# Tile 6's second-layer sums, row product and dense tower moved earlier within the last tile's units

A Trainium2 kernel in raw Bass, reviewed for correctness before it was run.

## The reference

~~~python
import numpy as np
import jax
import jax.numpy as jnp
def _softmax(x, axis=-1):
    return jax.nn.softmax(x, axis=axis)
def _gelu(x):
    return jax.nn.gelu(x, approximate=True)
def _silu(x):
    return jax.nn.silu(x)
def _sigmoid(x):
    return jax.nn.sigmoid(x)
def _layernorm(x, axis=-1, eps=1e-05):
    m = jnp.mean(x, axis=axis, keepdims=True)
    v = jnp.var(x, axis=axis, keepdims=True)
    return (x - m) / jnp.sqrt(v + eps)
def _scatter_add(tgt, idx, src, axis=0):
    return tgt.at[idx].add(src)
def _segment_sum(src, seg, n):
    return jax.ops.segment_sum(src, seg, n)
kernel_name = 'mk_dlrm_tower_d1_rec_r8_a10dfa'
def setup_inputs(seed: int=0):
    np.random.seed(seed)
    _w = jnp.asarray
    def _rec_inputs():
        import jax
        import jax.numpy as jnp
        _tk = jax.random.key(seed)
        dense_ctx = jax.random.normal(jax.random.fold_in(_tk, 190), (1024, 16), jnp.float32)
        ids = jnp.stack([jax.random.randint(jax.random.fold_in(_tk, 200 + f), (1024,), 0, v, jnp.int32) for f, v in enumerate([12500, 125000, 125000, 12500, 1250, 125000, 1250, 1000, 1000, 12500, 1000, 1000, 12500, 1250, 1000, 1250, 1000, 125000, 1250, 1250, 125000, 1000, 125000, 1250, 1000, 12500, 1000, 1250, 1250, 1250, 1250, 125000])], axis=1)
        tbl_0 = 0.05 * jax.random.normal(jax.random.fold_in(_tk, 500 + 0), (12500, 32), jnp.float32)
        tbl_1 = 0.05 * jax.random.normal(jax.random.fold_in(_tk, 500 + 1), (125000, 32), jnp.float32)
        tbl_2 = 0.05 * jax.random.normal(jax.random.fold_in(_tk, 500 + 2), (125000, 32), jnp.float32)
        tbl_3 = 0.05 * jax.random.normal(jax.random.fold_in(_tk, 500 + 3), (12500, 32), jnp.float32)
        tbl_4 = 0.05 * jax.random.normal(jax.random.fold_in(_tk, 500 + 4), (1250, 32), jnp.float32)
        tbl_5 = 0.05 * jax.random.normal(jax.random.fold_in(_tk, 500 + 5), (125000, 32), jnp.float32)
        tbl_6 = 0.05 * jax.random.normal(jax.random.fold_in(_tk, 500 + 6), (1250, 32), jnp.float32)
        tbl_7 = 0.05 * jax.random.normal(jax.random.fold_in(_tk, 500 + 7), (1000, 32), jnp.float32)
        tbl_8 = 0.05 * jax.random.normal(jax.random.fold_in(_tk, 500 + 8), (1000, 32), jnp.float32)
        tbl_9 = 0.05 * jax.random.normal(jax.random.fold_in(_tk, 500 + 9), (12500, 32), jnp.float32)
        tbl_10 = 0.05 * jax.random.normal(jax.random.fold_in(_tk, 500 + 10), (1000, 32), jnp.float32)
        tbl_11 = 0.05 * jax.random.normal(jax.random.fold_in(_tk, 500 + 11), (1000, 32), jnp.float32)
        tbl_12 = 0.05 * jax.random.normal(jax.random.fold_in(_tk, 500 + 12), (12500, 32), jnp.float32)
        tbl_13 = 0.05 * jax.random.normal(jax.random.fold_in(_tk, 500 + 13), (1250, 32), jnp.float32)
        tbl_14 = 0.05 * jax.random.normal(jax.random.fold_in(_tk, 500 + 14), (1000, 32), jnp.float32)
        tbl_15 = 0.05 * jax.random.normal(jax.random.fold_in(_tk, 500 + 15), (1250, 32), jnp.float32)
        tbl_16 = 0.05 * jax.random.normal(jax.random.fold_in(_tk, 500 + 16), (1000, 32), jnp.float32)
        tbl_17 = 0.05 * jax.random.normal(jax.random.fold_in(_tk, 500 + 17), (125000, 32), jnp.float32)
        tbl_18 = 0.05 * jax.random.normal(jax.random.fold_in(_tk, 500 + 18), (1250, 32), jnp.float32)
        tbl_19 = 0.05 * jax.random.normal(jax.random.fold_in(_tk, 500 + 19), (1250, 32), jnp.float32)
        tbl_20 = 0.05 * jax.random.normal(jax.random.fold_in(_tk, 500 + 20), (125000, 32), jnp.float32)
        tbl_21 = 0.05 * jax.random.normal(jax.random.fold_in(_tk, 500 + 21), (1000, 32), jnp.float32)
        tbl_22 = 0.05 * jax.random.normal(jax.random.fold_in(_tk, 500 + 22), (125000, 32), jnp.float32)
        tbl_23 = 0.05 * jax.random.normal(jax.random.fold_in(_tk, 500 + 23), (1250, 32), jnp.float32)
        tbl_24 = 0.05 * jax.random.normal(jax.random.fold_in(_tk, 500 + 24), (1000, 32), jnp.float32)
        tbl_25 = 0.05 * jax.random.normal(jax.random.fold_in(_tk, 500 + 25), (12500, 32), jnp.float32)
        tbl_26 = 0.05 * jax.random.normal(jax.random.fold_in(_tk, 500 + 26), (1000, 32), jnp.float32)
        tbl_27 = 0.05 * jax.random.normal(jax.random.fold_in(_tk, 500 + 27), (1250, 32), jnp.float32)
        tbl_28 = 0.05 * jax.random.normal(jax.random.fold_in(_tk, 500 + 28), (1250, 32), jnp.float32)
        tbl_29 = 0.05 * jax.random.normal(jax.random.fold_in(_tk, 500 + 29), (1250, 32), jnp.float32)
        tbl_30 = 0.05 * jax.random.normal(jax.random.fold_in(_tk, 500 + 30), (1250, 32), jnp.float32)
        tbl_31 = 0.05 * jax.random.normal(jax.random.fold_in(_tk, 500 + 31), (125000, 32), jnp.float32)
        _rk = jax.random.fold_in(_tk, 7)
        W_top1 = 0.0606339 * jax.random.normal(jax.random.fold_in(_tk, 801), (272, 512), jnp.float32)
        W_top2 = 0.0441942 * jax.random.normal(jax.random.fold_in(_tk, 802), (512, 256), jnp.float32)
        W_top3 = 0.0625 * jax.random.normal(jax.random.fold_in(_tk, 803), (256, 1), jnp.float32)
        b_top1 = jnp.zeros((512,), jnp.float32)
        b_top2 = jnp.zeros((256,), jnp.float32)
        return (dense_ctx, ids, tbl_0, tbl_1, tbl_2, tbl_3, tbl_4, tbl_5, tbl_6, tbl_7, tbl_8, tbl_9, tbl_10, tbl_11, tbl_12, tbl_13, tbl_14, tbl_15, tbl_16, tbl_17, tbl_18, tbl_19, tbl_20, tbl_21, tbl_22, tbl_23, tbl_24, tbl_25, tbl_26, tbl_27, tbl_28, tbl_29, tbl_30, tbl_31, W_top1, b_top1, W_top2, b_top2, W_top3)
    dense_ctx, ids, tbl_0, tbl_1, tbl_2, tbl_3, tbl_4, tbl_5, tbl_6, tbl_7, tbl_8, tbl_9, tbl_10, tbl_11, tbl_12, tbl_13, tbl_14, tbl_15, tbl_16, tbl_17, tbl_18, tbl_19, tbl_20, tbl_21, tbl_22, tbl_23, tbl_24, tbl_25, tbl_26, tbl_27, tbl_28, tbl_29, tbl_30, tbl_31, W_top1, b_top1, W_top2, b_top2, W_top3 = _rec_inputs()
    def _L0_rec_setup():
        import jax, jax.numpy as jnp
        import numpy as np
        B, N, K = (256, 32, 32)
        CIN_SIZE = [128, 128]
        key = jax.random.key(seed)
        k1, k2, k3 = jax.random.split(key, 3)
        inputs = jax.random.normal(k1, (B, N, K), dtype=jnp.float32)
        W0 = jax.random.normal(k2, (N * N, CIN_SIZE[0]), dtype=jnp.float32) * 0.04
        W1 = jax.random.normal(k3, (N * CIN_SIZE[0], CIN_SIZE[1]), dtype=jnp.float32) * 0.02
        return {'inputs': inputs, 'W0': W0, 'W1': W1}
    _L0_rec_all = _L0_rec_setup()
    _L0_rec_in = {k: v for k, v in _L0_rec_all.items() if k in ('W0', 'W1')}
    del _L0_rec_all
    return {'dense_ctx': dense_ctx, 'ids': ids, 'tbl_0': tbl_0, 'tbl_1': tbl_1, 'tbl_2': tbl_2, 'tbl_3': tbl_3, 'tbl_4': tbl_4, 'tbl_5': tbl_5, 'tbl_6': tbl_6, 'tbl_7': tbl_7, 'tbl_8': tbl_8, 'tbl_9': tbl_9, 'tbl_10': tbl_10, 'tbl_11': tbl_11, 'tbl_12': tbl_12, 'tbl_13': tbl_13, 'tbl_14': tbl_14, 'tbl_15': tbl_15, 'tbl_16': tbl_16, 'tbl_17': tbl_17, 'tbl_18': tbl_18, 'tbl_19': tbl_19, 'tbl_20': tbl_20, 'tbl_21': tbl_21, 'tbl_22': tbl_22, 'tbl_23': tbl_23, 'tbl_24': tbl_24, 'tbl_25': tbl_25, 'tbl_26': tbl_26, 'tbl_27': tbl_27, 'tbl_28': tbl_28, 'tbl_29': tbl_29, 'tbl_30': tbl_30, 'tbl_31': tbl_31, 'W_top1': W_top1, 'b_top1': b_top1, 'W_top2': W_top2, 'b_top2': b_top2, 'W_top3': W_top3, 'L0_rec_W0': _L0_rec_in['W0'], 'L0_rec_W1': _L0_rec_in['W1']}
def reference(dense_ctx, ids, tbl_0, tbl_1, tbl_2, tbl_3, tbl_4, tbl_5, tbl_6, tbl_7, tbl_8, tbl_9, tbl_10, tbl_11, tbl_12, tbl_13, tbl_14, tbl_15, tbl_16, tbl_17, tbl_18, tbl_19, tbl_20, tbl_21, tbl_22, tbl_23, tbl_24, tbl_25, tbl_26, tbl_27, tbl_28, tbl_29, tbl_30, tbl_31, W_top1, b_top1, W_top2, b_top2, W_top3, L0_rec_W0, L0_rec_W1):
    import jax
    import jax.numpy as jnp
    def _L0_rec_ref(inputs, W0, W1):
        import jax, jax.numpy as jnp
        import numpy as np
        B, N, K = (256, 32, 32)
        CIN_SIZE = [128, 128]
        b, n, k = inputs.shape
        x = inputs
        res = []
        for W in (W0, W1):
            prev = x.shape[1]
            z = jnp.einsum('bhd,bmd->bhmd', inputs, x).reshape(b, n * prev, k)
            x = jnp.einsum('bpd,pj->bjd', z, W)
            res.append(x)
        out = jnp.sum(jnp.concatenate(res, axis=1), axis=-1)
        return out
    e = jnp.stack([tbl_0[ids[:, 0]], tbl_1[ids[:, 1]], tbl_2[ids[:, 2]], tbl_3[ids[:, 3]], tbl_4[ids[:, 4]], tbl_5[ids[:, 5]], tbl_6[ids[:, 6]], tbl_7[ids[:, 7]], tbl_8[ids[:, 8]], tbl_9[ids[:, 9]], tbl_10[ids[:, 10]], tbl_11[ids[:, 11]], tbl_12[ids[:, 12]], tbl_13[ids[:, 13]], tbl_14[ids[:, 14]], tbl_15[ids[:, 15]], tbl_16[ids[:, 16]], tbl_17[ids[:, 17]], tbl_18[ids[:, 18]], tbl_19[ids[:, 19]], tbl_20[ids[:, 20]], tbl_21[ids[:, 21]], tbl_22[ids[:, 22]], tbl_23[ids[:, 23]], tbl_24[ids[:, 24]], tbl_25[ids[:, 25]], tbl_26[ids[:, 26]], tbl_27[ids[:, 27]], tbl_28[ids[:, 28]], tbl_29[ids[:, 29]], tbl_30[ids[:, 30]], tbl_31[ids[:, 31]]], axis=1)
    z = _L0_rec_ref(e, L0_rec_W0, L0_rec_W1)
    z = z.reshape(z.shape[0], -1)
    h = jnp.concatenate([z, dense_ctx], axis=1)
    h = jnp.maximum(h @ W_top1 + b_top1, 0.0)
    h = jnp.maximum(h @ W_top2 + b_top2, 0.0)
    y = h @ W_top3
    return y
_drawn_inputs = setup_inputs
def setup_inputs(seed=0):
    import zlib
    import numpy as np
    out = dict(_drawn_inputs(seed))
    spreads = {'b_top1': (0.0, 0.1), 'b_top2': (0.0, 0.1)}
    factors = {'tbl_0': 4.61,
     'tbl_1': 4.969,
     'tbl_2': 4.815,
     'tbl_3': 5.208,
     'tbl_4': 4.885,
     'tbl_5': 4.97,
     'tbl_6': 4.971,
     'tbl_7': 5.186,
     'tbl_8': 5.024,
     'tbl_9': 4.932,
     'tbl_10': 4.631,
     'tbl_11': 5.052,
     'tbl_12': 5.215,
     'tbl_13': 4.79,
     'tbl_14': 4.898,
     'tbl_15': 4.766,
     'tbl_16': 5.259,
     'tbl_17': 5.055,
     'tbl_18': 5.463,
     'tbl_19': 5.092,
     'tbl_20': 4.78,
     'tbl_21': 4.988,
     'tbl_22': 5.023,
     'tbl_23': 5.026,
     'tbl_24': 5.037,
     'tbl_25': 4.935,
     'tbl_26': 4.587,
     'tbl_27': 5.153,
     'tbl_28': 5.121,
     'tbl_29': 5.042,
     'tbl_30': 4.735,
     'tbl_31': 4.638,
     'L0_rec_W1': 8.0}
    for name, (base, spread) in spreads.items():
        noise = np.random.default_rng([zlib.crc32(name.encode()), seed]).standard_normal(out[name].shape)
        drawn = base * np.exp(spread * noise) if base else spread * noise
        out[name] = jnp.asarray(drawn.astype(out[name].dtype))
    for name, factor in factors.items():
        out[name] = (out[name] * factor).astype(out[name].dtype)
    return out
~~~

## The kernel before

This version passed the check below.

~~~python
import concourse.bass as bass
from concourse import mybir
from contextlib import ExitStack
import itertools
F32 = mybir.dt.float32
I32 = mybir.dt.int32
ALU = mybir.AluOpType
ACT = mybir.ActivationFunctionType
P = 128
N_FIELDS = 32
DIM = 32
NQ = 4
HALF = 16
SUB = 8
PAIRS = 24
RING = 12
THIRD = 32
MORE = 16
RTC = 2 * P + MORE
RAB = HALF * HALF
ONES = 16
SLOTS = 59
Y1T = 7
def off(s):
    if s < SUB // 2:
        return SUB * (s - 1)
    return PAIRS + 4 if s == SUB // 2 else SUB * (SUB - s - 1) + s
def pair_columns():
    cols = [None] * RTC
    for p in range(4):
        f0 = SUB * p
        for s in range(1, SUB):
            for i in range(SUB - s):
                cols[32 * p + off(s) + i] = (f0 + i, f0 + i + s)
        for i in range(4):
            cols[32 * p + PAIRS + i] = (f0 + i, f0 + i)
            cols[2 * P + 4 * p + i] = (f0 + 4 + i, f0 + 4 + i)
    for X in range(2):
        for i in range(SUB):
            for k in range(SUB):
                cols[P + 64 * X + SUB * i + k] = (HALF * X + i, HALF * X + SUB + k)
    return cols
def dlrm_cin_tower(nc, dense_t, ids, bases, table, w_top1, w_dense, vec_in, w_top2, w0_cols, w0_rows, w1, out):
    F, D, L = N_FIELDS, DIM, P
    B = out.shape[0]
    ND, H1, H2 = dense_t.shape[0], w_top1.shape[2], w_top2.shape[2]
    TILES = B // P
    UNITS = 4
    UG = 8
    GROUPS = 8
    TRIOS = 3
    SLOTS_TILE = UNITS * TRIOS
    TOTAL = TILES * SLOTS_TILE
    ALL = TILES * UNITS
    C33 = F + 1
    C17 = HALF + 1
    EB = NQ * 2 * C17
    N1, N2 = H1 // P, H2 // P
    NZ = 5
    W1P = 8
    KT = 56
    ctx = ExitStack()
    with ctx:
        def sb(name, shape, dt=F32):
            return ctx.enter_context(nc.sbuf_tensor(name, shape, dt))
        def ps(name, shape):
            return ctx.enter_context(nc.psum_tensor(name, shape, F32))
        def sem(name):
            return ctx.enter_context(nc.semaphore(name))
        def view(t, at, dims):
            return bass.AP(t.tensor, t.offset + at, [list(t.ap[0])] + [list(d) for d in dims])
        ident = sb("ident", [P, P])
        idc = sb("idc", [P, TILES, P // NQ], I32)
        base = sb("base", [P, 1], I32)
        rows = sb("rows", [P, TILES, P // NQ], I32)
        sym = sb("sym", [P, RTC + RAB])
        y1w = sb("y1w", [P, Y1T, P])
        wt1 = sb("wt1", [P, 2, H1])
        wt1d = sb("wt1d", [P, H1])
        wt2 = sb("wt2", [P, N1, H2])
        dT = sb("dT", [P, B])
        vec = sb("vec", [P, N1 + 2 * N2])
        wt3 = sb("wt3", [P, N2, P])
        emb = [sb(f"emb{i}", [P, P // NQ, D]) for i in range(2)]
        eT = sb("eT", [P, 4 * GROUPS * RING])
        eblk = [sb(f"eblk{i}", [P, GROUPS, NQ, 2 * C17]) for i in range(2)]
        zP = [sb(f"zP{i}", [P, GROUPS, P]) for i in range(2)]
        zQ = [sb(f"zQ{i}", [P, GROUPS, 2, 64]) for i in range(2)]
        z3 = [sb(f"z3{i}", [P, GROUPS, THIRD]) for i in range(2)]
        TS = [sb(f"TS{i}", [P, SLOTS, P]) for i in range(2)]
        RT = sb("RT", [P, F, RTC])
        RX = sb("RX", [P, F, RAB])
        QC = sb("QC", [P, HALF, P])
        TH = sb("TH", [P, F, THIRD])
        zf = sb("zf", [P, 2, P])
        h1 = sb("h1", [P, N1, P])
        h2 = sb("h2", [P, N2, P])
        y = [sb(f"y{i}", [1, P]) for i in range(2)]
        w1s = TS[1][:, 0:F, :]
        raw = TS[0][:, 0:5, :].rearrange("p a b -> p (a b)")[:, 0:RTC + RAB]
        raw_y1 = TS[0][:, 5:5 + Y1T, :]
        C = RX[:, :, :].rearrange("p h (x l) -> p (h x) l", l=L)
        PA = [ps(f"PA{i}", [P, 512]) for i in range(2)]
        QB = [ps(f"QB{i}", [P, 512]) for i in range(2)]
        T3 = ps("T3", [P, 512])
        ET = ps("ET", [P, 512])
        WA = ps("WA", [P, 512])
        M = ps("M", [P, N1, P])
        const_s = sem("const_s")
        table_loaded = sem("table_loaded")
        ids_loaded = sem("ids_loaded")
        w0_loaded = sem("w0_loaded")
        y1_loaded = sem("y1_loaded")
        w1_loaded = [sem(f"w1_loaded{i}") for i in range(W1P)]
        tower_loaded = sem("tower_loaded")
        rows_made = sem("rows_made")
        zeroed = sem("zeroed")
        ones_set = sem("ones_set")
        tower_zero = sem("tower_zero")
        sym_made = sem("sym_made")
        y1w_made = sem("y1w_made")
        wt3_made = sem("wt3_made")
        gathered = [[sem(f"gathered{i}{j}") for j in range(UNITS)] for i in range(2)]
        rt_made = sem("rt_made")
        rx_made = sem("rx_made")
        rt_kept = sem("rt_kept")
        rx_kept = sem("rx_kept")
        own_first = [sem(f"own_first{i}") for i in range(2)]
        own_added = [sem(f"own_added{i}") for i in range(2)]
        early_first = sem("early_first")
        late_first = sem("late_first")
        added = sem("added")
        c_made = sem("c_made")
        c_kept = sem("c_kept")
        et_made = sem("et_made")
        eblk_made = sem("eblk_made")
        z_made = sem("z_made")
        p_made = sem("p_made")
        p_kept = sem("p_kept")
        q_made = sem("q_made")
        q_kept = sem("q_kept")
        t3_made = sem("t3_made")
        t3_kept = sem("t3_kept")
        t3_also = sem("t3_also")
        y2_made = sem("y2_made")
        y2_kept = sem("y2_kept")
        y1_made = sem("y1_made")
        y1_kept = sem("y1_kept")
        l1_made = sem("l1_made")
        l1_kept = sem("l1_kept")
        l1_also = sem("l1_also")
        l2_made = sem("l2_made")
        l2_kept = sem("l2_kept")
        l2_also = sem("l2_also")
        y_made = sem("y_made")
        y_kept = sem("y_kept")
        y_stored = [sem(f"y_stored{i}") for i in range(2)]
        def wait(eng, s, value):
            if value > 0:
                eng.wait_ge(s, value)
        END = TILES - 1
        CB = KT // 4
        def trio(r):
            return range(3 * r, min(3 * r + 3, GROUPS))
        ACROSS, REST, REST1 = C33, 50, 58
        def slot_of(kt):
            if kt < F:
                return kt + (kt >= HALF)
            return ACROSS + 1 + kt - F if kt < F + HALF else REST + kt - F - HALF
        Y1_SLOTS = (ONES, ACROSS, REST1, REST + 4, REST + 5, REST + 6, REST + 7)
        C_AT = SLOTS_TILE - 4
        C_TO = (0, 3, 6, 10, CB)
        L1_BANKS = (PA[0][:, 0:P], PA[1][:, 0:P], QB[0][:, 0:P], QB[1][:, 0:P])
        L2_BANKS = (T3[:, 0:P], ET[:, 0:P])
        Y2_TO = (0, 19, 38, KT)
        def early(u):
            return u + 1 if len(EARLY_AT) <= u + 1 < UNITS else None
        EARLY_AT = (8, 18)
        FREE, WITH_W1 = 2 * UG, 12
        block = ctx.enter_context(nc.Block())
        @block.sync
        def _(eng):
            eng.dma_start(idc[:, :, :], ids).then_inc(ids_loaded, 16)
            eng.dma_start(base[:, :], bases).then_inc(ids_loaded, 16)
            eng.dma_start(sym[:, :], w0_cols[0]).then_inc(w0_loaded, 16)
            eng.dma_start(raw, w0_cols[1]).then_inc(w0_loaded, 16)
            per = F // W1P
            for i in range(W1P):
                eng.dma_start(w1s[:, per * i:per * i + per, :], w1[:, per * i:per * i + per, :]).then_inc(w1_loaded[i], 16)
            eng.dma_start(y1w[:, :, :], w0_rows[0]).then_inc(y1_loaded, 16)
            eng.dma_start(raw_y1, w0_rows[1]).then_inc(y1_loaded, 16)
            eng.dma_start(wt1[:, :, :], w_top1).then_inc(tower_loaded, 16)
            eng.dma_start(wt2[:, :, :], w_top2).then_inc(tower_loaded, 16)
            eng.dma_start(vec[:, :], vec_in).then_inc(tower_loaded, 16)
            eng.wait_ge(tower_zero, 3)
            eng.dma_start(wt1d[0:ND, :], w_dense).then_inc(tower_loaded, 16)
            eng.dma_start(dT[0:ND, :], dense_t).then_inc(tower_loaded, 16)
            for k in range(TILES):
                eng.wait_ge(y_kept, k + 1)
                eng.dma_start(out[P * k:P * k + P, :].rearrange("b o -> o b"), y[k % 2][:, :]).then_inc(y_stored[k % 2], 16)
            for par in range(2):
                eng.wait_ge(y_stored[par], 16 * (TILES // 2))
        @block.gpsimd
        def _(eng):
            eng.memset(ident[:, :], 0.0).then_inc(const_s, 1)
            eng.wait_ge(const_s, 1)
            eng.affine_select(out=ident[:, :], in_=ident[:, :], compare_op=ALU.not_equal, fill=1.0,
                              base=0, pattern=[[-1, P]], channel_multiplier=1).then_inc(const_s, 1)
            def pace(n):
                if n < FREE:
                    return
                if n < FREE + WITH_W1:
                    eng.wait_ge(rt_made, SUB + 2 * (n - FREE) + 1)
                    return
                n -= FREE + WITH_W1
                u, x = divmod(n, 10) if n < 10 * UNITS else divmod(n - 2 * UNITS, UG)
                if x < 6:
                    eng.wait_ge(p_made, TRIOS * u + x // 2 + 1)
                else:
                    eng.wait_ge(t3_made, u + 1)
            eng.wait_ge(rows_made, 1)
            for k in range(TILES):
                par = k % 2
                for unit in range(UNITS):
                    wait(eng, et_made, UNITS * (k - 2) + unit + 1)
                    for g in range(UG * unit, UG * unit + UG):
                        pace(P // NQ * k + g)
                        eng.indirect_dma_start(emb[par][:, g, :], None, table,
                                               bass.IndirectOffsetOnAxis(rows[:, k, g:g + 1], 0))\
                           .then_inc(gathered[par][unit], 16)
        @block.scalar
        def _(eng):
            def copy(dst, src):
                return eng.activation(dst, src, ACT.Copy)
            def rt_copy(h):
                eng.wait_ge(rt_made, h + 1)
                copy(RT[:, h, :], PA[h % 2][:, 0:RTC]).then_inc(rt_kept, 1)
            def rx_copy(p):
                eng.wait_ge(rx_made, p + 1)
                copy(RX[:, 2 * p:2 * p + 2, :].rearrange("p h x -> p (h x)"), QB[p % 2][:, :]).then_inc(rx_kept, 1)
            def eblk_copy(u):
                if u == 0:
                    eng.wait_ge(zeroed, 5)
                    eng.wait_ge(ones_set, 4 * NQ)
                eng.wait_ge(et_made, u + 1)
                wait(eng, t3_made, u - 1)
                for v in range(NQ):
                    r = slice(DIM * v, DIM * v + DIM)
                    dst = view(eblk[u % 2][r, :, :, :], 2 * C17 * v + 1, [[EB, GROUPS], [C17, 2], [1, HALF]])
                    copy(dst, ET[r, 0:GROUPS * F].rearrange("p (g x h) -> p g x h", x=2, h=HALF)).then_inc(eblk_made, 1)
                for at, n in ((0, SUB), (SUB, RING - SUB)):
                    copy(view(eT[:, :], at, [[RING, 4 * GROUPS], [1, n]]), view(ET[:, :], 0, [[SUB, 4 * GROUPS], [1, n]])).then_inc(eblk_made, 1)
            def part_copy(t):
                k, j = divmod(t, SLOTS_TILE)
                unit, r = divmod(j, TRIOS)
                n = NQ * len(trio(r))
                b0 = 32 * unit + NQ * trio(r)[0]
                eng.wait_ge(p_made, t + 1)
                if j == 0:
                    wait(eng, y2_made, k - 1)
                    wait(eng, y1_made, k - 1)
                copy(view(TS[k % 2][:, :, :], b0, [[P, C33], [1, n]]), view(PA[t % 2][:, :], 0, [[1, C33], [C33, n]])).then_inc(p_kept, 1)
            def across_copy(u):
                k, unit = divmod(u, UNITS)
                eng.wait_ge(q_made, u + 1)
                for x in range(2):
                    copy(view(TS[k % 2][:, :, :], P * ACROSS + 32 * unit + HALF * x, [[P, C17], [1, HALF]]),
                         view(QB[x][:, :], 0, [[1, C17], [C17, HALF]])).then_inc(q_kept, 1)
            def rest_copies(u, j):
                k, unit = divmod(u, UNITS)
                b0 = 32 * unit + 8 * j
                src = T3[32 * j:32 * j + 32, :]
                eng.wait_ge(t3_made, u + 1)
                for q in range(NQ):
                    copy(view(TS[k % 2][32 * q:32 * q + 32, :, :], P * REST + b0, [[4 * P, 2], [P, 4], [1, 8]]),
                         view(src, q, [[C17, 2], [4, 4], [C33, 8]])).then_inc(t3_also if j >= 2 else t3_kept, 1)
                copy(TS[k % 2][0:32, REST1, b0:b0 + 8], view(src, ONES, [[C33, 8]])).then_inc(t3_also if j >= 2 else t3_kept, 1)
            def c_copy(q):
                eng.wait_ge(c_made, q + 1)
                bank = WA[:, :] if q % 2 else M[:, :, :].rearrange("p a b -> p (a b)")
                copy(C[:, 4 * q:4 * q + 4, :].rearrange("p a l -> p (a l)"), bank).then_inc(c_kept, 1)
            def y2_copy(k):
                eng.wait_ge(y2_made, k + 1)
                wait(eng, l1_made, k)
                copy(zf[:, 1, :], WA[:, 0:P]).then_inc(y2_kept, 1)
            def y1_copy(k):
                eng.wait_ge(y1_made, k + 1)
                wait(eng, l1_made, k)
                copy(zf[:, 0, :], M[:, 0, :]).then_inc(y1_kept, 1)
            def hidden1(k):
                eng.wait_ge(l1_made, k + 1)
                wait(eng, l2_made, k)
                for a in range(N1):
                    eng.activation(h1[:, a, :], M[:, a, :], ACT.Relu, bias=vec[:, a:a + 1]).then_inc(l1_kept, 1)
            def hidden2(k):
                eng.wait_ge(l2_made, k + 1)
                wait(eng, y_made, k)
                for a in range(N2):
                    eng.activation(h2[:, a, :], M[:, a, :], ACT.Relu, bias=vec[:, N1 + a:N1 + a + 1]).then_inc(l2_kept, 1)
            def y_copy(k):
                eng.wait_ge(y_made, k + 1)
                wait(eng, y_stored[k % 2], 16 * (k // 2))
                copy(y[k % 2][:, :], M[0:1, 0, :]).then_inc(y_kept, 1)
            eng.wait_ge(const_s, 2)
            copy(h2[:, 0, 0:1], ident[:, 0:1]).then_inc(table_loaded, 1)
            eng.wait_ge(table_loaded, 1)
            for h in range(F):
                rt_copy(h)
                if h % 2 == 1:
                    rx_copy(h // 2)
                if h in EARLY_AT:
                    eblk_copy(EARLY_AT.index(h))
            eng.wait_ge(tower_loaded, 16 * 5)
            copy(wt3[:, :, 0], vec[:, N1 + N2:]).then_inc(wt3_made, 1)
            for u in range(ALL):
                k, unit = divmod(u, UNITS)
                if early(u) is not None:
                    eblk_copy(early(u))
                if k > 0:
                    eblk_copy(u)
                    if unit == UNITS - 1:
                        y1_copy(k - 1)
                for r in range(TRIOS):
                    t = TRIOS * u + r
                    if k > 0 and r == 0:
                        across_copy(u - 1)
                        for j in range(2, NQ):
                            rest_copies(u - 1, j)
                        if unit == UNITS - 1:
                            hidden1(k - 1)
                    part_copy(t)
                    if k == 0 and r == 0 and u > 0:
                        across_copy(u - 1)
                    if k == 0 and r < 2 and u > 0:
                        for j in ((0, 1), (2, 3))[r]:
                            rest_copies(u - 1, j)
                    if C_AT <= t < SLOTS_TILE:
                        for q in range(C_TO[t - C_AT], C_TO[t - C_AT + 1]):
                            c_copy(q)
                    if k > 0 and unit == UNITS - 1 and r == TRIOS - 1:
                        hidden2(k - 1)
                if k > 0 and unit == UNITS - 2:
                    y2_copy(k - 1)
                if k > 0 and unit == UNITS - 1:
                    y_copy(k - 1)
            across_copy(ALL - 1)
            for j in range(2, NQ):
                rest_copies(ALL - 1, j)
            y1_copy(END)
            y2_copy(END)
            for c in range(0, N1, 2):
                eng.wait_ge(l1_made, END + c + 1)
                eng.activation(h1[:, c, :], L1_BANKS[c], ACT.Relu, bias=vec[:, c:c + 1]).then_inc(l1_kept, 1)
            eng.wait_ge(l2_made, END + 1)
            eng.activation(h2[:, 0, :], L2_BANKS[0], ACT.Relu, bias=vec[:, N1:N1 + 1]).then_inc(l2_kept, 1)
            y_copy(END)
        @block.vector
        def _(eng):
            def add(dst, a, b, s):
                eng.tensor_tensor(dst, a, b, ALU.add).then_inc(s, 1)
            def rt(h, col, dims):
                return view(RT[:, :, :], RTC * h + col, dims)
            def rx(X, h, c, other, by_c, by_h, by_other):
                to_c, to_other = (1, HALF) if X == 0 else (HALF, 1)
                dims = [[to_c, by_c]] + [[RAB * a + to_other * b, n] for a, b, n in zip(by_h[0::2], by_other, by_h[1::2])]
                return view(RX[:, :, :], RAB * (HALF * X + h) + to_c * c + to_other * other, dims)
            def th(c, x, dims):
                return view(TH[:, :, :], THIRD * c + x, dims)
            def apart_across(X, e, c0, cn, second, s_done):
                for s in range(1, SUB) if second else range(0, SUB):
                    n = SUB - s if s else 4
                    dst = rt(HALF * (1 - X) + c0, 32 * (2 * X + e) + (off(s) if s else PAIRS), [[RTC, cn], [1, n]])
                    h, other = (s, 0) if second else (0, s)
                    add(dst, dst, rx(X, SUB * e + h, c0, SUB * e + other, cn, (1, n), (1,)), s_done)
            def both_across(X, c0, cn, second, s_done):
                for s in range(1, SUB) if second else range(0, SUB):
                    n = SUB - s if s else 4
                    dst = rt(HALF * (1 - X) + c0, 64 * X + (off(s) if s else PAIRS), [[RTC, cn], [32, 2], [1, n]])
                    h, other = (s, 0) if second else (0, s)
                    add(dst, dst, rx(X, h, c0, other, cn, (SUB, 2, 1, n), (SUB, 1)), s_done)
            def cross_first(X, c0, cn, s_done):
                dst = rt(HALF * (1 - X) + c0, P + 64 * X, [[RTC, cn], [SUB, SUB], [1, SUB]])
                add(dst, dst, rx(X, 0, c0, SUB, cn, (1, SUB, 0, SUB), (0, 1)), s_done)
            def cross_second(X, c0, cn, s_done):
                add(view(QC[:, :, :], P * c0 + 64 * X, [[P, cn], [SUB, SUB], [1, SUB]]),
                    rt(HALF * (1 - X) + c0, P + 64 * X, [[RTC, cn], [SUB, SUB], [1, SUB]]),
                    rx(X, SUB, c0, 0, cn, (0, SUB, 1, SUB), (1, 0)), s_done)
            def own_adds(X, e, second):
                f, c = (SUB, 1) if e == 0 else (1, SUB)
                for s in range(1, SUB) if second else range(0, SUB):
                    n = SUB - s if s else 4
                    dst = rt(HALF * X + SUB * (1 - e), 32 * (2 * X + e) + (off(s) if s else PAIRS), [[RTC, SUB], [1, n]])
                    h, other = (s, 0) if second else (0, s)
                    add(dst, dst, rt(HALF * X + SUB * e + h, P + 64 * X + f * other, [[c, SUB], [RTC + f, n]]),
                        (own_added if second else own_first)[X])
            def rest_across(X):
                add(th(HALF * (1 - X), SUB * X, [[THIRD, HALF], [4, 2], [1, 4]]),
                    rt(HALF * (1 - X), 2 * P + SUB * X, [[RTC, HALF], [4, 2], [1, 4]]),
                    rx(X, 4, 0, 4, HALF, (SUB, 2, 1, 4), (SUB, 1)), added)
            def rest_own(e):
                f, c = (SUB, 1) if e == 0 else (1, SUB)
                add(th(SUB * (1 - e), 4 * e, [[HALF * THIRD + SUB, 2], [THIRD, SUB], [1, 4]]),
                    rt(SUB * (1 - e), 2 * P + 4 * e, [[HALF * RTC + SUB, 2], [RTC, SUB], [1, 4]]),
                    rt(SUB * e + 4, P + 4 * f, [[HALF * RTC + 64, 2], [c, SUB], [RTC + f, 4]]), added)
            def rest_same(X):
                eng.tensor_copy(th(HALF * X, SUB * X, [[SUB * THIRD + 4, 2], [THIRD, SUB], [1, 4]]),
                                rt(HALF * X, 2 * P + SUB * X, [[SUB * RTC + 4, 2], [RTC, SUB], [1, 4]])).then_inc(added, 1)
            def own_sums(X):
                for e in range(2):
                    own_adds(X, e, False)
                eng.wait_ge(own_first[X], 2 * SUB)
                for e in range(2):
                    own_adds(X, e, True)
            def early_sums():
                eng.wait_ge(rt_kept, HALF + SUB)
                eng.wait_ge(rx_kept, (HALF + SUB) // 2)
                both_across(0, 0, SUB, False, early_first)
                cross_first(0, 0, SUB, early_first)
                apart_across(1, 0, 0, HALF, False, early_first)
                cross_first(1, 0, HALF, late_first)
                eng.wait_ge(early_first, 2 * SUB + 1)
                both_across(0, 0, SUB, True, added)
                cross_second(0, 0, SUB, added)
                apart_across(1, 0, 0, HALF, True, added)
            def late_sums(part):
                if part == 0:
                    eng.wait_ge(rt_kept, F)
                    eng.wait_ge(rx_kept, F // 2)
                    both_across(0, SUB, SUB, False, late_first)
                    cross_first(0, SUB, SUB, late_first)
                    apart_across(1, 1, 0, HALF, False, late_first)
                    for X in range(2):
                        rest_across(X)
                        rest_own(X)
                        rest_same(X)
                if part == 1:
                    own_sums(1)
                if part == 2:
                    eng.wait_ge(late_first, 2 * SUB + 2)
                    both_across(0, SUB, SUB, True, added)
                    cross_second(0, SUB, SUB, added)
                    apart_across(1, 1, 0, HALF, True, added)
                    cross_second(1, 0, HALF, added)
            def field(a, dims):
                return view(ET[:, :], a, dims)
            def copied(a, dims):
                return view(eT[:, :], a, dims)
            def products(u, part):
                parts, sides = 4 * GROUPS, 2 * GROUPS
                within, across, rest = zP[u % 2][:, :, :], zQ[u % 2][:, :, :, :], z3[u % 2][:, :, :]
                if part == 0:
                    eng.wait_ge(eblk_made, (NQ + 2) * (u + 1))
                    wait(eng, t3_made, u - 1)
                    eng.tensor_tensor(view(within, 0, [[32, parts], [SUB, 3], [1, SUB]]), field(0, [[SUB, parts], [0, 3], [1, SUB]]),
                                      copied(1, [[RING, parts], [1, 3], [1, SUB]]), ALU.mult).then_inc(z_made, 1)
                    eng.tensor_tensor(view(within, PAIRS, [[32, parts], [4, 2], [1, 4]]), field(0, [[SUB, parts], [0, 2], [1, 4]]),
                                      copied(0, [[RING, parts], [4, 2], [1, 4]]), ALU.mult).then_inc(z_made, 1)
                if part == 1:
                    eng.tensor_tensor(view(across, 0, [[64, sides], [SUB, SUB], [1, SUB]]),
                                      field(0, [[HALF, sides], [1, SUB], [0, SUB]]),
                                      copied(RING, [[2 * RING, sides], [0, SUB], [1, SUB]]), ALU.mult).then_inc(z_made, 1)
                if part == 2:
                    eng.tensor_tensor(view(rest, 0, [[THIRD, GROUPS], [4, 4], [1, 4]]), field(4, [[F, GROUPS], [SUB, 4], [1, 4]]),
                                      copied(4, [[4 * RING, GROUPS], [RING, 4], [1, 4]]), ALU.mult).then_inc(z_made, 1)
                    eng.tensor_copy(view(rest, MORE, [[THIRD, GROUPS], [1, HALF]]), field(0, [[F, GROUPS], [1, HALF]]))\
                       .then_inc(z_made, 1)
            def rest_copies(u, part):
                k, unit = divmod(u, UNITS)
                ts = TS[k % 2]
                eng.wait_ge(t3_made, u + 1)
                if unit == 0 and part == 0:
                    wait(eng, y2_made, k - 1)
                    wait(eng, y1_made, k - 1)
                for j, q in itertools.product(range(2), range(NQ + 1)):
                    if (5 * j + q) // 4 != part:
                        continue
                    b0 = 32 * unit + 8 * j
                    src = T3[32 * j:32 * j + 32, :]
                    if q < NQ:
                        eng.tensor_copy(view(ts[32 * q:32 * q + 32, :, :], P * REST + b0, [[4 * P, 2], [P, 4], [1, 8]]),
                                        view(src, q, [[C17, 2], [4, 4], [C33, 8]])).then_inc(t3_kept, 1)
                    else:
                        eng.tensor_copy(ts[0:32, REST1, b0:b0 + 8], view(src, ONES, [[C33, 8]])).then_inc(t3_kept, 1)
            eng.wait_ge(ids_loaded, 16 * 2)
            every = view(base[:, :], 0, [[0, TILES * P // NQ]])
            eng.tensor_tensor(rows[:, :, :].rearrange("p k g -> p (k g)"), idc[:, :, :].rearrange("p k g -> p (k g)"),
                              every, ALU.add).then_inc(rows_made, 1)
            eng.wait_ge(w0_loaded, 16 * 2)
            eng.tensor_tensor(sym[:, :], sym[:, :], raw, ALU.add).then_inc(sym_made, 1)
            for part in (wt1d[:, :], dT[:, :], wt3[:, :, :]):
                eng.memset(part, 0.0).then_inc(tower_zero, 1)
            for part in (eblk[0][:, :, :, :], eblk[1][:, :, :, :], TS[0][:, REST1, :], TS[1][:, REST1, :], TH[:, :, MORE:]):
                eng.memset(part, 0.0).then_inc(zeroed, 1)
            eng.wait_ge(zeroed, 5)
            for i in range(2):
                for v in range(NQ):
                    for one in (0, C17):
                        eng.memset(eblk[i][DIM * v:DIM * v + DIM, :, v, one], 1.0).then_inc(ones_set, 1)
            eng.wait_ge(y1_loaded, 16 * 2)
            eng.tensor_tensor(y1w[:, :, :], y1w[:, :, :], raw_y1, ALU.add).then_inc(y1w_made, 1)
            for u in range(len(EARLY_AT)):
                for part in range(3):
                    products(u, part)
            eng.wait_ge(rt_kept, HALF)
            own_sums(0)
            early_sums()
            for u in range(ALL):
                if u >= UNITS:
                    for part in range(3):
                        rest_copies(u - 1, part)
                if early(u) is not None:
                    for part in range(3):
                        products(early(u), part)
                if u >= UNITS:
                    for part in range(3):
                        products(u, part)
                if u < 3:
                    late_sums(u)
            for part in range(3):
                rest_copies(ALL - 1, part)
            eng.wait_ge(tower_loaded, 16 * 5)
            eng.wait_ge(l2_made, END)
            for c in range(1, N1, 2):
                eng.wait_ge(l1_made, END + c + 1)
                eng.tensor_scalar(h1[:, c, :], L1_BANKS[c], vec[:, c:c + 1], 0.0, ALU.add, ALU.max).then_inc(l1_also, 1)
            eng.wait_ge(y_made, END)
            eng.wait_ge(l2_made, END + 2)
            eng.tensor_scalar(h2[:, 1, :], L2_BANKS[1], vec[:, N1 + 1:N1 + 2], 0.0, ALU.add, ALU.max).then_inc(l2_also, 1)
        @block.tensor
        def _(eng):
            def w0_w1(h):
                if h % (F // W1P) == 0:
                    eng.wait_ge(w1_loaded[h // (F // W1P)], 16)
                wait(eng, rt_kept, h - 1)
                eng.matmul(PA[h % 2][:, 0:RTC], w1s[:, h, :], sym[:, 0:RTC], start=True, stop=True).then_inc(rt_made, 1)
                p, x = divmod(h, 2)
                if x == 0:
                    wait(eng, rx_kept, p - 1)
                m = eng.matmul(QB[p % 2][:, RAB * x:RAB * x + RAB], w1s[:, h, :], sym[:, RTC:RTC + RAB], start=True, stop=True)
                if x == 1:
                    m.then_inc(rx_made, 1)
            def weights(q):
                bank = WA[:, :] if q % 2 else M[:, :, :].rearrange("p a b -> p (a b)")
                if q == 0:
                    eng.wait_ge(added, 4 * (SUB - 1) + 9)
                    for X in range(2):
                        eng.wait_ge(own_added[X], 2 * (SUB - 1))
                wait(eng, c_kept, q - 1)
                for x in range(4):
                    kt = 4 * q + x
                    if kt < F:
                        piece = RT[:, kt, 0:P]
                    elif kt < F + HALF:
                        piece = QC[:, kt - F, :]
                    else:
                        n = 4 * (kt - F - HALF)
                        piece = TH[:, n:n + 4, :].rearrange("p c x -> p (c x)")
                    m = eng.transpose(bank[:, P * x:P * x + P], piece, ident[:, :])
                m.then_inc(c_made, 1)
            def emb_transposes(u):
                k, unit = divmod(u, UNITS)
                eng.wait_ge(gathered[k % 2][unit], 16 * UG * (k // 2 + 1))
                wait(eng, z_made, NZ * u)
                for q in range(2):
                    g = UG * unit + NQ * q
                    t = eng.transpose(ET[:, P * q:P * q + P], emb[k % 2][:, g:g + NQ, :].rearrange("p g d -> p (g d)"), ident[:, :])
                t.then_inc(et_made, 1)
            def triples(t):
                u, r = divmod(t, TRIOS)
                if r == 0:
                    eng.wait_ge(z_made, NZ * u + 2)
                if t == 0:
                    eng.wait_ge(rt_kept, F)
                    eng.wait_ge(rx_kept, F // 2)
                wait(eng, p_kept, t - 1)
                for x, g in enumerate(trio(r)):
                    m = eng.matmul(PA[t % 2][:, NQ * C33 * x:NQ * C33 * x + NQ * C33].rearrange("p (v c) -> p v c", c=C33),
                                   zP[u % 2][:, g, :], eblk[u % 2][:, g, :, 1:], start=True, stop=True)
                m.then_inc(p_made, 1)
            def across_triples(u):
                eng.wait_ge(z_made, NZ * u + 3)
                wait(eng, q_kept, 2 * u)
                for g in range(GROUPS):
                    at = NQ * C17 * (g % 4)
                    for X in range(2):
                        m = eng.matmul(QB[g // 4][64 * X:64 * X + 64, at:at + NQ * C17].rearrange("p (v c) -> p v c", c=C17),
                                       zQ[u % 2][:, g, X, :], eblk[u % 2][:, g, :, C17 * (1 - X):C17 * (2 - X)],
                                       start=True, stop=True)
                m.then_inc(q_made, 1)
            def other_triples(u):
                eng.wait_ge(z_made, NZ * u + 5)
                wait(eng, t3_kept, 10 * u)
                wait(eng, t3_also, 10 * u)
                for x in range(2):
                    for j in range(NQ):
                        g = 2 * j + x
                        at = NQ * C33 * x
                        m = eng.matmul(T3[32 * j:32 * j + 32, at:at + NQ * C33].rearrange("p (v c) -> p v c", c=C33),
                                       z3[u % 2][:, g, :], eblk[u % 2][:, g, :, 1:], start=True, stop=True)
                m.then_inc(t3_made, 1)
            def second(k, pieces):
                if pieces[0] == 0:
                    eng.wait_ge(p_kept, SLOTS_TILE * (k + 1))
                    eng.wait_ge(c_kept, CB)
                    wait(eng, y2_kept, k)
                if pieces[-1] >= F:
                    eng.wait_ge(q_kept, 2 * UNITS * (k + 1))
                if pieces[-1] >= F + HALF:
                    eng.wait_ge(t3_kept, 10 * UNITS * (k + 1))
                    eng.wait_ge(t3_also, 10 * UNITS * (k + 1))
                for kt in pieces:
                    m = eng.matmul(WA[:, 0:P], C[:, kt, :], TS[k % 2][:, slot_of(kt), :], start=(kt == 0), stop=(kt == KT - 1))
                if pieces[-1] == KT - 1:
                    m.then_inc(y2_made, 1)
            def first(k):
                eng.wait_ge(y1w_made, 1)
                eng.wait_ge(c_kept, CB)
                eng.wait_ge(p_kept, SLOTS_TILE * (k + 1))
                eng.wait_ge(q_kept, 2 * UNITS * (k + 1))
                eng.wait_ge(t3_kept, 10 * UNITS * (k + 1))
                eng.wait_ge(t3_also, 10 * UNITS * (k + 1))
                wait(eng, y_kept, k)
                for x, slot in enumerate(Y1_SLOTS):
                    m = eng.matmul(M[:, 0, :], y1w[:, x, :], TS[k % 2][:, slot, :], start=(x == 0), stop=(x == Y1T - 1))
                m.then_inc(y1_made, 1)
            def hidden1(k):
                eng.wait_ge(y1_kept, k + 1)
                eng.wait_ge(y2_kept, k + 1)
                eng.wait_ge(tower_loaded, 16 * 5)
                for a in range(N1):
                    cols = slice(P * a, P * a + P)
                    for c in range(2):
                        eng.matmul(M[:, a, :], wt1[:, c, cols], zf[:, c, :], start=(c == 0), stop=False)
                    m = eng.matmul(M[:, a, :], wt1d[:, cols], dT[:, P * k:P * k + P], start=False, stop=True)
                m.then_inc(l1_made, 1)
            def hidden2(k):
                eng.wait_ge(l1_kept, N1 * (k + 1))
                for a in range(N2):
                    cols = slice(P * a, P * a + P)
                    for c in range(N1):
                        m = eng.matmul(M[:, a, :], wt2[:, c, cols], h1[:, c, :], start=(c == 0), stop=(c == N1 - 1))
                m.then_inc(l2_made, 1)
            def result(k):
                eng.wait_ge(l2_kept, N2 * (k + 1))
                eng.wait_ge(wt3_made, 1)
                for a in range(N2):
                    m = eng.matmul(M[:, 0, :], wt3[:, a, :], h2[:, a, :], start=(a == 0), stop=(a == N2 - 1))
                m.then_inc(y_made, 1)
            def last_tile():
                second(END, range(KT - 14))
                first(END)
                second(END, range(KT - 14, KT))
                eng.wait_ge(y1_kept, TILES)
                for a in range(N1):
                    eng.matmul(L1_BANKS[a], wt1[:, 0, P * a:P * a + P], zf[:, 0, :], start=True, stop=False)
                for a in range(N1):
                    eng.matmul(L1_BANKS[a], wt1d[:, P * a:P * a + P], dT[:, P * END:P * END + P], start=False, stop=False)
                eng.wait_ge(y2_kept, TILES)
                for a in range(N1):
                    eng.matmul(L1_BANKS[a], wt1[:, 1, P * a:P * a + P], zf[:, 1, :], start=False, stop=True).then_inc(l1_made, 1)
                for c in range(N1):
                    if c % 2 == 0:
                        eng.wait_ge(l1_kept, N1 * END + c // 2 + 1)
                    else:
                        eng.wait_ge(l1_also, c // 2 + 1)
                    for a in range(N2):
                        m = eng.matmul(L2_BANKS[a], wt2[:, c, P * a:P * a + P], h1[:, c, :], start=(c == 0), stop=(c == N1 - 1))
                        if c == N1 - 1:
                            m.then_inc(l2_made, 1)
                eng.wait_ge(l2_kept, N2 * END + 1)
                eng.matmul(M[:, 0, :], wt3[:, 0, :], h2[:, 0, :], start=True, stop=False)
                eng.wait_ge(l2_also, 1)
                eng.matmul(M[:, 0, :], wt3[:, 1, :], h2[:, 1, :], start=False, stop=True).then_inc(y_made, 1)
            eng.wait_ge(const_s, 2)
            eng.wait_ge(sym_made, 1)
            for h in range(F):
                w0_w1(h)
                if h in EARLY_AT:
                    emb_transposes(EARLY_AT.index(h))
            for u in range(ALL):
                k, unit = divmod(u, UNITS)
                if early(u) is not None:
                    emb_transposes(early(u))
                if k > 0:
                    emb_transposes(u)
                    if unit < UNITS - 1:
                        second(k - 1, range(Y2_TO[unit], Y2_TO[unit + 1]))
                    else:
                        first(k - 1)
                        hidden1(k - 1)
                for r in range(TRIOS):
                    t = TRIOS * u + r
                    triples(t)
                    if r == 1 and k > 0 and unit == UNITS - 1:
                        hidden2(k - 1)
                    if r == TRIOS - 1:
                        across_triples(u)
                        other_triples(u)
                    if C_AT <= t < SLOTS_TILE:
                        for q in range(C_TO[t - C_AT], C_TO[t - C_AT + 1]):
                            weights(q)
                if k > 0 and unit == UNITS - 1:
                    result(k - 1)
            last_tile()
def kernel(**inputs):
    import numpy as np
    import concourse.bacc as bacc
    from concourse.bass_utils import run_bass_kernel_spmd
    F = N_FIELDS
    ids = np.asarray(inputs["ids"])
    batch = ids.shape[0]
    w0 = np.asarray(inputs["L0_rec_W0"])
    n_out = w0.shape[1]
    across = [(a, HALF + b) for a in range(HALF) for b in range(HALF)]
    pairs = pair_columns() + across
    cols = np.zeros((2, len(pairs), n_out), w0.dtype)
    for n, (a, b) in enumerate(pairs):
        cols[0, n] = w0[F * a + b]
        if a != b:
            cols[1, n] = w0[F * b + a]
    where = {pair: n for n, pair in enumerate(pairs)}
    by_row = np.zeros((2, P, Y1T, n_out), w0.dtype)
    by_row[:, :, 0], by_row[:, :, 1] = cols[:, 0:P], cols[:, P:2 * P]
    by_row[:, 0:MORE, 2] = cols[:, 2 * P:2 * P + MORE]
    for c in range(HALF):
        for a in range(HALF):
            by_row[:, 32 * (c % 4) + MORE + a, 3 + c // 4] = cols[:, where[a, HALF + c]]
    tiles = ids.reshape(batch // P, 4, 2, 4, 4, F).transpose(3, 5, 0, 1, 2, 4).reshape(P, batch // P, P // NQ)
    tables = [np.asarray(inputs[f"tbl_{f}"]) for f in range(F)]
    starts = [0] + list(itertools.accumulate(len(t) for t in tables))[:F - 1]
    bases = np.tile(np.array(starts, ids.dtype), NQ).reshape(P, 1)
    vec = np.concatenate([np.asarray(inputs[n]).reshape(-1, P) for n in ("b_top1", "b_top2", "W_top3")]).T
    w_top1, w_top2, w1 = (np.asarray(inputs[n]) for n in ("W_top1", "W_top2", "L0_rec_W1"))
    by_partition = [w[:len(w) // P * P].reshape(-1, P, w.shape[1]).transpose(1, 0, 2) for w in (w_top1, w_top2, w1)]
    laid = {"dense_t": np.asarray(inputs["dense_ctx"]).T, "ids": tiles, "W_top1": by_partition[0], "vec": vec,
            "W_dense": w_top1[len(w_top1) // P * P:], "W_top2": by_partition[1], "W0_cols": cols.transpose(0, 2, 1),
            "W0_rows": by_row, "W1": by_partition[2], "bases": bases, "table": np.concatenate(tables)}
    nc = bacc.Bacc("TRN2", target_bir_lowering=False, num_devices=1)
    arrays, aps = {}, {}
    for name, value in laid.items():
        a = np.ascontiguousarray(value)
        arrays[f"in_{name}"] = a
        aps[name] = nc.dram_tensor(f"in_{name}", a.shape, mybir.dt.from_np(a.dtype), kind="ExternalInput").ap()
    out = nc.dram_tensor("out_y", (batch, 1), F32, kind="ExternalOutput").ap()
    dlrm_cin_tower(nc, aps["dense_t"], aps["ids"], aps["bases"], aps["table"], aps["W_top1"], aps["W_dense"], aps["vec"],
                   aps["W_top2"], aps["W0_cols"], aps["W0_rows"], aps["W1"], out)
    r = run_bass_kernel_spmd(nc, [arrays], core_ids=[0])
    return r.results[0]["out_y"]
~~~

## The change

While the last batch tile's triples are being built, the kernel also finishes the previous tile: its second CIN sums, the row product `first`, the two hidden layers and the result. For that last trip the author spreads the sums over units 0 to 2 with `Y2_LAST`. `first` and `hidden1` then run in unit 2 and `hidden2` at the head of unit 3, so the previous tile's serial tower is mostly done before the final tile's own tail begins. All earlier tiles keep the old schedule. The scalar engine's copies and activations move to matching places.

~~~diff
--- before.py
+++ after.py
@@ -171,9 +171,9 @@
         C_AT = SLOTS_TILE - 4
         C_TO = (0, 3, 6, 10, CB)
         L1_BANKS = (PA[0][:, 0:P], PA[1][:, 0:P], QB[0][:, 0:P], QB[1][:, 0:P])
         L2_BANKS = (T3[:, 0:P], ET[:, 0:P])
-        Y2_TO = (0, 19, 38, KT)
+        Y2_TO, Y2_LAST = (0, 19, 38, KT), (0, 23, 46, KT)
         def early(u):
             return u + 1 if len(EARLY_AT) <= u + 1 < UNITS else None
         EARLY_AT = (8, 18)
         FREE, WITH_W1 = 2 * UG, 12
@@ -317,17 +317,22 @@
                 if early(u) is not None:
                     eblk_copy(early(u))
                 if k > 0:
                     eblk_copy(u)
-                    if unit == UNITS - 1:
+                    if k == END and unit == UNITS - 2:
+                        y2_copy(k - 1)
+                        y1_copy(k - 1)
+                    if k == END and unit == UNITS - 1:
+                        hidden2(k - 1)
+                    if k < END and unit == UNITS - 1:
                         y1_copy(k - 1)
                 for r in range(TRIOS):
                     t = TRIOS * u + r
                     if k > 0 and r == 0:
                         across_copy(u - 1)
                         for j in range(2, NQ):
                             rest_copies(u - 1, j)
-                        if unit == UNITS - 1:
+                        if k < END and unit == UNITS - 1:
                             hidden1(k - 1)
                     part_copy(t)
                     if k == 0 and r == 0 and u > 0:
                         across_copy(u - 1)
@@ -336,11 +341,13 @@
                             rest_copies(u - 1, j)
                     if C_AT <= t < SLOTS_TILE:
                         for q in range(C_TO[t - C_AT], C_TO[t - C_AT + 1]):
                             c_copy(q)
-                    if k > 0 and unit == UNITS - 1 and r == TRIOS - 1:
+                    if 0 < k < END and unit == UNITS - 1 and r == TRIOS - 1:
                         hidden2(k - 1)
-                if k > 0 and unit == UNITS - 2:
+                    if k == END and unit == UNITS - 2 and r == 1:
+                        hidden1(k - 1)
+                if 0 < k < END and unit == UNITS - 2:
                     y2_copy(k - 1)
                 if k > 0 and unit == UNITS - 1:
                     y_copy(k - 1)
             across_copy(ALL - 1)
@@ -682,17 +689,20 @@
                 if early(u) is not None:
                     emb_transposes(early(u))
                 if k > 0:
                     emb_transposes(u)
+                    y2_to = Y2_TO if k < END else Y2_LAST
                     if unit < UNITS - 1:
-                        second(k - 1, range(Y2_TO[unit], Y2_TO[unit + 1]))
-                    else:
+                        second(k - 1, range(y2_to[unit], y2_to[unit + 1]))
+                    if unit == (UNITS - 1 if k < END else UNITS - 2):
                         first(k - 1)
                         hidden1(k - 1)
+                    if k == END and unit == UNITS - 1:
+                        hidden2(k - 1)
                 for r in range(TRIOS):
                     t = TRIOS * u + r
                     triples(t)
-                    if r == 1 and k > 0 and unit == UNITS - 1:
+                    if r == 1 and 0 < k < END and unit == UNITS - 1:
                         hidden2(k - 1)
                     if r == TRIOS - 1:
                         across_triples(u)
                         other_triples(u)
~~~

## The check

The check is the build for the chip, then a run in the instruction-level simulator with its race detector on. The run must end, and the outputs must be finite and agree with the reference within bounds. The ways it can end:

A. it passes
B. a data race: two accesses to the same memory (SBUF, PSUM or DRAM) that nothing orders, a PSUM bank conflict among them
C. a semaphore race: a wait that different increments can meet, or an increment or clear that is not ordered with a wait and can change what the wait sees
D. deadlock or hang: instructions wait on each other for ever, whether the build finds the cycle, the simulator stops, or the run times out
E. NaN or inf turns up in an output or on the way
F. wrong values: finite, but they differ from the reference by more than the check allows
G. a read of memory that was never written or still holds another tile's data, or an access out of bounds
H. the build refuses the kernel: no space, an operand or instruction that the hardware rules do not allow, or a check of the builder such as low-precision accumulation
I. the chip stops the program with an error

## The review, before the run

Sizes: B = 1024, so TILES = 8, END = 7 and ALL = 32. Only k = 7 (u = 28 to 31) changes, and it finishes tile 6.

**Deadlock, the first risk.** The tensor and scalar engines now meet in new places.
- Tensor at u = 30 runs `emb_transposes(30)`, `second(6, 46..55)`, `first(6)`, then `hidden1(6)`, which waits for `y1_kept` and `y2_kept` at 7.
- Scalar at u = 30 runs `eblk_copy(30)`, `y2_copy(6)`, `y1_copy(6)`. `eblk_copy(30)` needs `et_made` 31, already issued by tensor, and `t3_made` 29, from u = 28. The two copies need `y2_made` and `y1_made` at 7, both produced before tensor stops. No cycle.
- `first(6)` waits `y_kept` 6. `y_copy(5)` runs at the end of scalar's u = 27.
- `triples(90)` waits `z_made` 152. Vector needs `eblk_made` 186 for it, and scalar delivers that before `y2_copy`.
- `triples(92)` waits `p_kept` 91, from `part_copy(90)` at r = 0, ahead of scalar `hidden1(6)` at r = 1.
- Scalar `hidden1(6)` needs `l1_made` 7, issued before `triples(90)`, and `l2_made` 6 from tile 5.
- Tensor at u = 31 runs `emb_transposes(31)` and then `hidden2(6)`, which waits `l1_kept` 28. Scalar gives that after `part_copy(91)`, which needs only `triples(91)`.
- Scalar at u = 31 runs `eblk_copy(31)` (`et_made` 32, issued before tensor `hidden2`), then `hidden2(6)` on `l2_made` 7. `triples(93)` needs `z_made` 157, fed by that `eblk_copy`.
- `result(6)` needs `l2_kept` 14. `y_copy(6)` follows at the end of u = 31.
- The gathers for tile 7 are paced by `p_made` of at most 83, so they are not held up.

**Piece ranges.** `Y2_LAST` gives 0..22, 23..45 and 46..55.
- The first range needs `p_kept` 84, `c_kept` 14 and `y2_kept` 6. The last comes from `y2_copy(5)` in tile 6.
- The second ends at 45, so `pieces[-1] >= F` waits `q_kept` 56. It stays below 48 and needs no rest slots.
- The third reaches 55 and waits `t3_kept` and `t3_also` at 280.
- All 56 pieces run once and in order. `start` is at 0, `stop` at 55, and `y2_made` rises once.

**PSUM.**
- M passes through `first`, `y1_copy`, `hidden1`, scalar `hidden1`, `hidden2`, scalar `hidden2`, `result` and `y_copy`. Each handover is guarded by `y1_made`, `y1_kept`, `l1_made`, `l1_kept`, `l2_made`, `l2_kept` and `y_made`. `first(7)` waits `y_kept` 7.
- Each accumulation group in M ends before the next `start` in that bank.
- WA is next written by `second(END, ...)`, behind `y2_kept` 7.
- PA, QB, T3 and ET keep their old guards.

**SBUF reuse.**
- `zf` is written after `l1_made` 6, and again for tile 7 after `l1_made` 7.
- `h1` is written after `l2_made` 6. The final vector writes wait `l2_made` 7, which follows `l1_kept` 28.
- `h2` waits `y_made` 6. The final vector write waits `y_made` 7.
- `TS[0]` holds tile 6 and has no later writer. `TS[1]` is opened by `y2_made` and `y1_made` 6, as before.

**Counts over all trips.**
- `y1_copy` and `y2_copy` still run exactly once per tile on scalar, and `hidden1` and `hidden2` exactly once for each of tiles 0 to 6. The `k < END` and `k == END` guards are complementary.
- The tail's offsets (`l1_made` END + c + 1, `l1_kept` 28 + 1, `l2_kept` 15) still hold.

**Numerics, shapes and memory.** Operands and summation order are unchanged. No new tile, dtype or instruction form appears, and no unwritten bytes become readable.

The place that deserves the least trust is the u = 30 handover, where tensor blocks in `hidden1(6)` until scalar has passed `eblk_copy(30)` and both copies. The numbers above close it.

A 95%, B 1.5%, C 0.5%, D 1.5%, E 0.2%, F 0.7%, G 0.2%, H 0.3%, I 0.1%.

Forecast: A

## The result

The version passed the check.

## An earlier try

An earlier version of this change failed with a data race:

~~~text
PsumBankConflict: PSUM bank conflict (core 0): Activation READ(M) and the earlier PE WRITE(M) both use PSUM bank 7, partitions 0-31, and nothing orders them: the earlier instruction is PE instruction #425 and engine Activation is only synchronized with PE instructions through #423. Two engines may not access one 2048-byte PSUM bank within the same 32-partition quadrant at the same time, reads included and whether or not their bytes overlap (here partitions 0-127 on PE and 0-127 on Activation): the bank is one single-ported RAM per partition and the hardware does not arbitrate. On trn2 the NEFF runs to completion and NRT reports TRAINIUM_NC_ERROR_TYPE_PSUM_COLLISION (NRT_EXEC_COMPLETED_WITH_ERR, code 1004), a colliding read can return corrupted data and a colliding Activation or DVE write is mostly dropped; measured for every pairing of a PE write, an Activation read or write and a DVE read or write in one block, clean across quadrants and across banks. Order the two with a semaphore wait, or put them on different banks. (neuron-cc's scheduler fences such pairs, in a pass concourse does not run; Tile serializes the accesses to each PSUM bank.)
[cut]
~~~

From that version to this one:

~~~diff
--- before.py
+++ after.py
@@ -631,15 +631,14 @@
                     m = eng.matmul(M[:, 0, :], y1w[:, x, :], TS[k % 2][:, slot, :], start=(x == 0), stop=(x == Y1T - 1))
                 m.then_inc(y1_made, 1)
             def hidden1(k):
+                eng.wait_ge(y1_kept, k + 1)
                 eng.wait_ge(y2_kept, k + 1)
                 eng.wait_ge(tower_loaded, 16 * 5)
-                for a in (1, 2, 3, 0):
+                for a in range(N1):
                     cols = slice(P * a, P * a + P)
-                    eng.matmul(M[:, a, :], wt1d[:, cols], dT[:, P * k:P * k + P], start=True, stop=False)
-                    eng.matmul(M[:, a, :], wt1[:, 1, cols], zf[:, 1, :], start=False, stop=False)
-                    if a == 1:
-                        eng.wait_ge(y1_kept, k + 1)
-                    m = eng.matmul(M[:, a, :], wt1[:, 0, cols], zf[:, 0, :], start=False, stop=True)
+                    for c in range(2):
+                        eng.matmul(M[:, a, :], wt1[:, c, cols], zf[:, c, :], start=(c == 0), stop=False)
+                    m = eng.matmul(M[:, a, :], wt1d[:, cols], dT[:, P * k:P * k + P], start=False, stop=True)
                 m.then_inc(l1_made, 1)
             def hidden2(k):
                 eng.wait_ge(l1_kept, N1 * (k + 1))
~~~

## Which parts matter

Each of these was run through the same check:

- the change without its part at lines 321 to 321 (from `if unit == UNITS - 1:`) of the kernel before: deadlocked ("DeadlockException: Deadlock detected! / simulate(): machine quiescent with 17 timeline(s) still parked — deadlock: /   core 0 I-2296: parked on SemWait { wait: SyncWait { sync_type: semaphore, id: 145, ant_name: Some("p_made"), wait_mode: sem_ge_imm, wait_value: Some(91), wait_reg: None }, receive_overhead_ns: 8 }")
- the change without its part at lines 329 to 329 (from `if unit == UNITS - 1:`) of the kernel before: failed with a data race ("RaceCondition: Single-core race (core 0) / WRITE(h1) without proper synchronization with prior op READ(h1) which is PE instruction #1880, but this WRITE is only synchronized with PE instructions through #1875. / Prior Instruction I-5632 :  PE Matmult out=[dt.float32@ET_set:[[512, 128], [1, 128]]] in=[dt.float32@h1_set:[[512, 128], [1, 128]], dt.float32@wt2_set+128:[[1024, 128], [1, 128]]] start_tensor_calc=True stop_tensor_calc=False tile_size=(128, 128) tile_position=(0, 0) ")

## Why

Only the trip k = END = 7 (units u = 28 to 31) changes. It finishes tile 6 with two engines that must meet at new places.

**Handover in u = 30.** Tensor runs `first(6)` and `hidden1(6)` before `triples(90)`, and `hidden1` opens with `eng.wait_ge(y1_kept, k + 1)` and `eng.wait_ge(y2_kept, k + 1)`, both for 7. Scalar runs `y2_copy(k - 1)` and `y1_copy(k - 1)` right after `eblk_copy(30)`, ahead of `part_copy(90)`. Tensor therefore gets both counts without owing scalar anything later.

The run without the part at line 321 decides this. There `y1_copy(6)` falls back to u = 31, and `y2_copy(6)` and scalar `hidden2(6)` vanish. On scalar, `part_copy(90)` stands before `y1_copy(6)`. On tensor, `hidden1(6)` stands before `triples(90)`. Scalar parks on `p_made` 91, which is the printed wait, while tensor needs `y1_kept` 7. What tensor itself was parked on is cut from the message; the code gives it.

**One run per tile.** The tail counts totals, so a step that runs twice can break it. Scalar `hidden1(6)` runs after r = 1 in u = 30, and `if k < END and unit == UNITS - 1:` stops the old call in u = 31.

Without the part at line 329 both calls run. `l1_kept` then reaches 32 before the tail, and tensor's wait for `N1 * END + c // 2 + 1` = 29 passes at once. Tensor reads `h1[:, 0, :]` before scalar's tail activation writes it.

The printed message fits. A matmul from `wt2` into ET occurs only in `last_tile`, and offset 128 with start set and stop clear is c = 0, a = 1. Counting tensor's matmuls and transposes from one, setup and tile 0 take 256. Seven further trips of 221 reach 1803, and the tail's c = 0, a = 1 is #1880. #1875 is the first matmul that raises `l1_made` in the tail, which is what scalar waits for before its write.

Scalar `hidden2(6)` has the same exposure: left in its old place as well, it would raise `l2_kept` past the tail's 15. This was not run.

**Bank M.** `M` holds `N1` × `P` = 512 fp32 columns, one 2 KiB bank. `y1_copy` reads `M[:, 0, :]`, and `hidden1` writes all four column blocks. The wait for `y1_kept` must precede the first write to any of them.

The earlier try wrote `M[:, 1, :]` with two matmuls before that wait. By the same count `first(0)` ends at #423, and the two matmuls of `hidden1(0)` are #424 and #425; #423 and #425 are the numbers reported. This takes the rest of that version to match the printed one up to there. The fault struck in u = 7, inside the old schedule: it came from the reordered `hidden1`, not from the moved units. The final version puts the `y1_kept` wait first again.

**Second sums.** `Y2_LAST` gives 0..22, 23..45 and 46..55. Every piece runs once, and `y2_made` rises at piece 55, before `first(6)`. Leaving this part out was not run.

The runs do not show each tensor-side part to be needed, and no run shows a time gained.

## On a chip

The pass shows ordering and values, not time, and nothing shown says whether the earlier tower makes the kernel faster on a chip. Per the Trainium skill's "PSUM — Partial Sum Buffer", accesses by two engines that collide in one bank and quadrant can return wrong data and end the run with status 1004 on a chip, even at disjoint columns, so the order on `M` matters there as well.

## The review in hindsight

The forecast of A was right. The deciding step was the walk through u = 30, which listed "`eblk_copy(30)`, `y2_copy(6)`, `y1_copy(6)`" on scalar, in the code ahead of `part_copy(90)`, and named that handover as the least trusted place. The run without the part at line 321 deadlocked exactly there, with scalar parked on `p_made` 91.

"The `k < END` and `k == END` guards are complementary" and "The tail's offsets ... still hold" closed the second exposure, which the run without the part at line 329 turned into a race on `h1`. The review did not say how a doubled call would fail, though it had the count itself, "`l1_kept` 28 + 1". It also listed `y1_kept` among M's guards and called M "that bank", without saying that writes to M's other column blocks need that guard too, the point on which the earlier try broke. Neither gap changes the verdict.

## What to carry to other kernels

When a step is moved within a schedule shared by two engines, check whether its partner on the other engine must move too, and check that each wait's increment stands before anything that waits on the blocked engine. Check that the old place is closed: a step that runs twice raises its cumulative count again and can let a later wait pass early. Before reordering matmuls ahead of a wait, check the whole PSUM bank, since another engine's read of other columns in the same bank and quadrant can still collide.
